# A change to a kernel

A Trainium2 kernel in Tile for eight cores. Each change is traced through the code before it is run; then its result is given, and at the end why.

## The inputs

From the reference program:

~~~python
kernel_name = 'mk_xattn_ffn_d1_seqx_r8_9eff33'
~~~

The reference program's inputs, by name, type and shape, before any split over the cores:

~~~text
x: bfloat16 [4, 256, 256]
ctx_512: bfloat16 [4, 256, 64]
L0_xattn_W0: bfloat16 [8, 64, 32]
L0_xattn_a_self0: bfloat16 [8, 32]
L0_xattn_a_neigh0: bfloat16 [8, 32]
L0_xattn_b0: bfloat16 [8, 32]
L0_xattn_W1: bfloat16 [8, 256, 32]
L0_xattn_a_self1: bfloat16 [8, 32]
L0_xattn_a_neigh1: bfloat16 [8, 32]
L0_xattn_b1: bfloat16 [8, 32]
L0_ffn_attn_norm_w: bfloat16 [256]
L0_ffn_q_w: bfloat16 [2048, 256]
L0_ffn_k_w: bfloat16 [512, 256]
L0_ffn_v_w: bfloat16 [512, 256]
L0_ffn_o_w: bfloat16 [256, 2048]
L0_ffn_q_norm_w: bfloat16 [128]
L0_ffn_k_norm_w: bfloat16 [128]
L0_ffn_ffn_norm_w: bfloat16 [256]
L0_ffn_gate_w: bfloat16 [8, 256]
L0_ffn_wg: bfloat16 [8, 176, 256]
L0_ffn_wu: bfloat16 [8, 176, 256]
L0_ffn_wd: bfloat16 [8, 256, 176]
~~~

## The kernel

This version passes the check below. Parts that the changes do not touch are left out, as marked.

~~~python
import numpy as np
import ml_dtypes
import concourse.bass as bass
from concourse import mybir, dve_ops
from concourse.replica_groups import get_dma_mask_from_physical, logical_to_physical_core_id
from concourse.libnrt import PhysicalAddress
F = mybir.dt.float32
BF = mybir.dt.bfloat16
H16 = mybir.dt.float16
AF = mybir.ActivationFunctionType
ALU = mybir.AluOpType
AX = mybir.AxisListType
def input_shard_spec():
    b = ("core_a", "core_b")
    return {
        "x": (b, "hbm", None),
        "ctx_512": (b, None, None),
        "L0_ffn_q_w": ("hbm", None),
        "L0_ffn_k_w": ("hbm", None),
        "L0_ffn_v_w": ("hbm", None),
        "L0_ffn_o_w": (None, "hbm"),
    }
def _tables():
    freqs = 1.0 / 1000000.0 ** (np.arange(0, 128, 2, dtype=np.float32) / 128)
    ang = np.outer(np.arange(256, dtype=np.float32), freqs).astype(np.float32)
    cos, sin = np.cos(ang), np.sin(ang)
    cT = np.concatenate([cos.T, cos.T], 0)
    sT = np.concatenate([sin.T, sin.T], 0)
    cr = np.concatenate([cos, cos], 1).reshape(2, 128, 128).transpose(1, 0, 2).reshape(128, 256)
    sr = np.concatenate([-sin, sin], 1).reshape(2, 128, 128).transpose(1, 0, 2).reshape(128, 256)
    ident = np.eye(128, dtype=np.float32)
    t = np.arange(128)
    mask = np.where(t[None, :] <= t[:, None], 0.0, -1e30).astype(np.float32)
    iota = np.tile(np.arange(8, dtype=np.float32), (128, 1))
    first = np.concatenate([ident, mask], 1).astype(ml_dtypes.bfloat16)
    return first, np.concatenate([cT, sT, cr, sr, iota], 1).astype(ml_dtypes.bfloat16)
PLAN = [
    ("K0", 0, 1), ("K1", 0, 0), ("hv", 2, -1), ("kn0", 1, -1), ("Q2", 0, 0), ("eps", 2, -1), ("rv", 3, -1),
    ("kn1", 2, -1), ("Q0", 0, 1), ("ksq0", 1, -1), ("ksq1", 2, -1), ("Q1", 0, 2), ("qcp2", 1, -1), ("kra0", 2, -1),
    ("Q3", 0, 0), ("rk1", 3, -1), ("kln", 1, -1), ("qs2", 2, -1), ("krb0", 2, -1), ("qcp0", 1, -1), ("kd0", 2, -1),
    ("krope1", 3, -1), ("qcp1", 1, -1), ("krope0", 2, -1), ("qma0", 2, -1), ("ktr0", 0, 2), ("qcp3", 1, -1),
    ("qs0", 2, -1), ("qmb0", 2, -1), ("kev0", 1, -1), ("qss0", 0, 1), ("V", 0, 2), ("qmb1", 2, -1), ("qn0", 1, -1),
    ("qs1", 2, -1), ("sc0", 0, 1), ("qma1", 2, -1), ("vx", 1, -1), ("qss1", 0, 1), ("kd1", 2, -1), ("sc1", 0, 0),
    ("mx0", 2, -1), ("qn1", 1, -1), ("qs3", 3, -1), ("ktr1", 0, 0), ("sc2", 0, 2), ("nm0", 2, -1), ("mx1", 2, -1),
    ("kev1", 1, -1), ("sc3", 0, 0), ("ex0", 1, -1), ("qmb2", 3, -1), ("qma2", 2, -1), ("nm1", 2, -1), ("mx2", 2, -1),
    ("ex1", 1, -1), ("tr0", 0, 0), ("qma3", 3, -1), ("nm2", 2, -1), ("qss2", 0, 1), ("mx3", 2, -1), ("sc4", 0, 1),
    ("qn2", 1, -1), ("sc5", 0, 2), ("nm3", 2, -1), ("ae0", 2, -1), ("ex3", 1, -1), ("mx4", 2, -1), ("qmb3", 3, -1),
    ("pv0", 0, 0), ("tr1", 0, 1), ("mx5", 2, -1), ("ex2", 1, -1), ("tr3", 0, 0), ("rc0", 2, -1), ("nm4", 2, -1),
    ("nm5", 2, -1), ("ae1", 2, -1), ("sc6", 0, 0), ("ex4", 1, -1), ("ae3", 2, -1), ("sc7", 0, 0), ("mx6", 2, -1),
    ("pv1", 0, 2), ("ex5", 1, -1), ("mx7", 2, -1), ("tr2", 0, 1), ("tr4", 0, 1), ("ae2", 1, -1), ("nm7", 2, -1),
    ("rc1", 2, -1), ("pv3", 0, 2), ("ae4", 2, -1), ("an0", 1, -1), ("nm6", 2, -1), ("an1", 2, -1), ("pv4", 0, 1),
    ("ex7", 1, -1), ("pv2", 0, 1), ("rc3", 2, -1), ("tr5", 0, 0), ("an3", 2, -1), ("tt0", 0, 0), ("tt1", 0, 2),
    ("rc4", 2, -1), ("pde1", 0, 2), ("ex6", 1, -1), ("an4", 2, -1), ("ae5", 2, -1), ("tt3", 0, 1), ("ao0", 2, -1),
    ("ao1", 2, -1), ("tr7", 0, 0), ("ao3", 2, -1), ("tr6", 0, 2), ("rc2", 2, -1), ("ae7", 1, -1), ("pv5", 0, 0),
    ("an2", 2, -1), ("tt4", 0, 0), ("pde2", 0, 0), ("vde1", 2, -1), ("ae6", 1, -1), ("pv7", 0, 1), ("ao4", 1, -1),
    ("rc5", 2, -1), ("pv6", 0, 0), ("ry", 1, -1), ("an5", 2, -1), ("tt2", 0, 2), ("pde0", 0, 2), ("rc7", 2, -1),
    ("ao2", 1, -1), ("an7", 2, -1), ("po0", 0, 0), ("tt5", 0, 1), ("po1", 0, 0), ("y", 3, -1), ("op0", 0, -1),
    ("vde0", 1, -1), ("rc6", 2, -1), ("op1", 0, -1), ("an6", 2, -1), ("op2", 0, -1), ("vde2", 2, -1), ("tt7", 0, 1),
    ("ao5", 1, -1), ("tt6", 0, 2), ("op3", 0, -1), ("ao7", 1, -1), ("op4", 0, -1), ("ao6", 1, -1), ("op5", 0, -1),
    ("op6", 0, -1), ("op7", 0, -1),
]
PLAN_E3 = [
    ("pde3", 0, 0),
]
PLAN2 = [
    ("ha1", 1, -1), ("hid", 2, -1), ("vde3", 1, -1), ("ha0", 2, -1), ("lm", 0, 2), ("sq", 2, -1), ("r3", 3, -1),
    ("pg0", 0, 0), ("mx", 2, -1), ("xh", 3, -1), ("pu0", 0, 0), ("ix", 2, -1), ("pg1", 0, 0), ("d2", 2, -1),
    ("pu1", 0, 0), ("t1", 1, -1), ("if", 2, -1), ("pg2", 0, 1), ("dl", 2, -1), ("pg3", 0, 2), ("t8", 1, -1),
    ("ma", 2, -1), ("pu2", 0, 1), ("th0", 1, -1), ("ms", 2, -1), ("th1", 1, -1), ("md", 2, -1), ("th2", 1, -1),
    ("ea", 2, -1), ("th3", 1, -1), ("cu", 2, -1), ("eb", 2, -1), ("pr0", 2, -1), ("mt0", 0, 0), ("me0", 1, -1),
    ("pr1", 2, -1), ("pu3", 0, 0), ("pr2", 2, -1), ("mt1", 0, 0), ("me1", 1, -1), ("pr3", 2, -1), ("dwa0", 0, 2),
    ("ec", 2, -1), ("mt2", 0, 0), ("me2", 1, -1), ("dn", 2, -1), ("dwb0", 0, -1), ("dn2", 2, -1), ("dwa1", 0, -1),
    ("mt3", 0, 1), ("me3", 2, -1), ("dwb1", 0, -1), ("rd", 2, -1), ("dw2", 0, -1), ("cb", 2, -1), ("dw3", 0, -1),
    ("fo", 2, -1),
]
def kernel(tc, ins, outs):
    nc = tc.nc
    ins = {k: v[tuple(slice(None) for _ in v.shape)] for k, v in ins.items()}
    out = outs[0][:, :, :]
    V, S, G, PE, SP = nc.vector, nc.scalar, nc.gpsimd, nc.tensor, nc.sync
    RG = [list(range(8))]
    t_first, t_rest = _tables()
    const_a = nc.inline_tensor(t_first, name="const_a")
    const_b = nc.inline_tensor(t_rest, name="const_b")
    X = {k.replace("L0_xattn_", "").replace("L0_ffn_", ""): v for k, v in ins.items()}
    with (
        tc.sbuf_pool(name="w", bufs=1) as wp,
        tc.sbuf_pool(name="t", bufs=2) as tp,
        tc.psum_pool(name="ps", bufs=1) as pp,
    ):
        cnt = [0]
        def W(shape, dt=BF, name=None):
            cnt[0] += 1
            return wp.tile(shape, dt, name=name or f"w{cnt[0]}", tag=f"w{cnt[0]}")
        def T(shape, dt, tag, bufs=2):
            return tp.tile(shape, dt, name=tag, tag=tag, bufs=bufs)
        def PZ(shape, dt=F):
            return pp.tile(shape, dt, name="z", tag="z", bufs=4)
        def PB(shape, dt=F):
            return pp.tile(shape, dt, name="b", tag="b", bufs=2)
        def PW(shape, dt=BF):
            return pp.tile(shape, dt, name="wt", tag="wt", bufs=2)
        def PBB(shape):
            return PB(shape, BF)
        def PZ_bf(shape):
            return PZ(shape, BF)
        def ecopy(E, o, i):
            (E.copy if E is S else E.tensor_copy)(o, i)
        S.preload_act_table_set("natural_log_exp_and_others")
        junk = W([128, 256])
        V.memset(junk[:], 0.0)
        ctx = W([128, 2, 128])
        V.memset(ctx[:, :, 64:128], 0.0)
        V.memset(ctx[:, :, 64:65], 1.0)
        W0 = W([128, 8, 32])
        V.memset(W0[64:128], 0.0)
        hsel = W([128, 2], F)
        for arm in tc.SwitchCoreId([mybir.EngineType.DVE]):
# ... lines 119 to 122 left out
        S.dma_start(out=ca[:], in_=const_a[:, :])
# ... lines 124 to 127 left out
        def aload(eng, i, n, k):
            eng.dma_start(out=aas[0:k, i, :], in_=X[n].flatten().partition_broadcast(k))
# ... lines 130 to 133 left out
        S.dma_start(out=W0[64:65].rearrange("p h o -> p (h o)"), in_=X["b0"].flatten().unsqueeze(0))
# ... lines 135 to 143 left out
        wkb = W([128, 128])
        cb = W([128, 1032])
        SP.dma_start(out=cb[:], in_=const_b[:, :])
        cT = cb[:, 0:256]
        sT = cb[:, 256:512]
        cr = cb[:, 512:768].rearrange("p (r d) -> p r d", r=2)
        sr = cb[:, 768:1024].rearrange("p (r d) -> p r d", r=2)
        iota8 = cb[:, 1024:1032]
        kw = W([128, 4, 256])
        SP.dma_start(out=kw[:, 0:2], in_=X["k_w"].rearrange("(j p) d -> p j d", p=128))
# ... lines 154 to 170 left out
        wd = W([128, 2, 4, 384])
        mhalf = W([128, 4], F)
        V.memset(mhalf[:], -0.5)
        eps5 = W([128, 1], F)
        V.memset(eps5[:], 1e-5)
        onec = W([128, 1])
        V.memset(onec[:], 1.0)
# ... lines 178 to 187 left out
        ev2 = W([128, 4, 256])
        vx = W([128, 2, 2, 129])
        G.memset(vx[:, :, :, 128:129], 1.0)
        avg = W([128, 128])
        G.memset(avg[:], 1.0 / 128)
# ... lines 193 to 200 left out
        for w_ in (16, 8, 4, 2):
            G.tensor_tensor(upv[:, :, 0:w_], upv[:, :, 0:w_], upv[:, :, w_ : 2 * w_], ALU.add)
        u1_done = G.tensor_tensor(
            U1[:].rearrange("p i c h -> p (i c h)"), upv[:, :, 0], upv[:, :, 1], ALU.add
        )
        with tc.issue_after(u1_done.ins):
            G.memset(ev[:], 0.0)
            G.memset(ev2[:], 0.0)
            xm1 = W([128, 256], F)
            G.tensor_scalar(xm1[:], x_bf[:], -1.0, None, ALU.add)
        def rsqrt_act(o, i, bias):
            ln = W([128, o.shape[1]], F)
            S.activation(ln[:], i, AF.Ln, bias=bias)
            S.activation(o, ln[:], AF.Exp, scale=-0.5)
        wkvT = W([128, 2, 512])
        wqT = W([128, 2, 1024])
# ... lines 217 to 221 left out
        def tr_kv(c):
            pt = PW([128, 4, 128])
            for j in range(4):
                PE.transpose(pt[:, j, :], kw[:, j, c * 128 : (c + 1) * 128], ident)
            return lambda E: ecopy(E, wkvT[:, c, :], pt[:].rearrange("p j o -> p (j o)"))
        def tr_q(c):
            pt = PW([128, 8, 128])
            for j in range(8):
                PE.transpose(pt[:, j, :], qw[:, j, c * 128 : (c + 1) * 128], ident)
            return lambda E: ecopy(E, wqT[:, c, :], pt[:].rearrange("p j o -> p (j o)"))
        def tr_o(c):
            pt = PW([128, 8, 128])
            for j in range(8):
                PE.transpose(pt[:, j, :], ow[:, c, j * 128 : (j + 1) * 128], ident)
            return lambda E: ecopy(E, owT[:, :, c * 128 : (c + 1) * 128], pt[:])
        def tr_gu(n, PW=PW):
            src, dst = ((wg, wgT), (wu, wuT))[n // 4]
            c = n % 4 // 2
            lo, hi = ((0, 6), (6, 11))[n % 2]
            pt = PW([128, 8, 128])
            for k in range(lo, hi):
                PE.transpose(pt[:, k - lo, :], src[:, k, c * 128 : (c + 1) * 128], ident)
            return lambda E: ecopy(
                E, dst[:, c, lo * 128 : hi * 128], pt[:, 0 : hi - lo, :].rearrange("p k o -> p (k o)")
            )
        def tr_d(i, PW=PW):
            pt = PW([128, 3, 2, 128])
            for k in range(3):
                for c in range(2):
                    PE.transpose(pt[:, k, c, :], wd[:, c, i, 128 * k : 128 * k + 128], ident)
            return lambda E: ecopy(E, wdT[:, 3 * i : 3 * i + 3, :], pt[:].rearrange("p k c o -> p k (c o)"))
        def tr_g(PW=PW):
            pt = PW([128, 2, 8])
            for c in range(2):
                PE.transpose(pt[:, c, :], gw[:, c * 128 : (c + 1) * 128], ident[0:8, 0:8])
            return lambda E: ecopy(E, gT[:], pt[:])
        def peer(arm, rank):
            ph = logical_to_physical_core_id(arm.logical - arm.logical % 8 + rank, arm.node_id_4)
            pa = PhysicalAddress.from_phys(ph, node_id=arm.node_id_4)
            return pa, get_dma_mask_from_physical(arm.pa.phys, ph)
        def peer_mask(arm, src, dst):
            base_ = arm.logical - arm.logical % 8
            ph = [logical_to_physical_core_id(base_ + r, arm.node_id_4) for r in (src, dst)]
            return get_dma_mask_from_physical(*ph)
        def exchange(full, own):
            with tc.collective(replica_groups=RG, shared_outs=[full[:]], sems=1, alternate_barrier_sems=True) as cc:
                (recv,) = cc.sems
                for arm in tc.SwitchCoreId([mybir.EngineType.Pool]):
# ... lines 270 to 285 left out
        ENG = {mybir.EngineType.PE, mybir.EngineType.Activation, mybir.EngineType.DVE}
        with tc.manual_schedule(engines=ENG):
            def warm(n, k=256):
                if n:
                    ps = PW([128, 256], F)
                    for i in range(n):
                        PE.matmul(ps[:, 0:k], junk[:, 0:128], junk[:, 0:k], start=True, stop=True)
            warm(8)
            ident16 = W([128, 128], H16)
            S.copy(ident16[:], ident)
            ident4 = W([128, 128])
            S.activation(ident4[:], ident, AF.Copy, scale=4.0)
            cxT = W([128, 2, 128], H16)
            cxo = W([128, 128], H16)
# ... lines 300 to 302 left out
            V.tensor_copy(cxT[:], pt[:])
            V.tensor_scalar(cxo[:], cxT[:, 0, :], hsel[:, 0:1], None, ALU.mult)
            V.scalar_tensor_tensor(cxo[:], cxT[:, 1, :], hsel[:, 1:2], cxo[:], ALU.mult, ALU.add)
            warm(10)
            pr = W([128, 2, 256])
            with nc.allow_low_precision("bf16 projection vector"):
                for i in (1, 0):
                    V.tensor_tensor(pr[0:64, i], W0[0:64].rearrange("p h o -> p (h o)"), aas[0:64, i], ALU.mult)
                V.tensor_reduce(
                    U0[0:64].rearrange("p i h -> p (i h)"), pr[0:64].rearrange("p i (h o) -> p (i h) o", h=8), AX.X, ALU.add
                )
            st = W([128, 6], F)
# ... lines 315 to 319 left out
            class Gat:
                def __init__(g_, U, n, own, every, f, fin, modes='mmmm'):
                    g_.modes = modes
                    g_.U, g_.n, g_.own, g_.every, g_.f, g_.fin = U, n, own, every, f, fin
                    g_.z, g_.L, g_.nm, g_.p, g_.pt, g_.pT, g_.pv, g_.r, g_.e = ({} for _ in range(9))
                    g_.zs, g_.ri = {}, {}
                def s(g_, g, cs):
                    if g not in g_.z:
                        g_.z[g] = PZ([128, 2, 256])
                    for c in cs:
                        PE.matmul(
                            g_.z[g][:], g_.own[c],
                            g_.U(0, c)[:, 2 * g : 2 * g + 2].unsqueeze(2).to_broadcast([128, 2, 256]),
                            start=(c == 0), stop=False, skip_group_check=True,
                        )
                def cols(g_):
                    pt = PB([128, 8])
                    for c in range(g_.n):
                        PE.matmul(pt[:], g_.own[c], g_.U(0, c), start=(c == 0), stop=(c == g_.n - 1))
                    g_.sb = W([128, 8], F)
                    V.tensor_copy(g_.sb[:], pt[:])
                def w(g_, g):
                    bias = g_.modes[g] != "m"
                    if bias:
                        g_.z[g] = PZ([128, 2, 256])
                    for k in range(2):
                        h = 2 * g + k
                        for c in range(g_.n):
                            PE.matmul(
                                g_.z[g][:, k, :], g_.U(1, c)[:, h : h + 1].to_broadcast([128, 128]), g_.every[c],
                                start=(bias and c == 0), stop=False, skip_group_check=True,
                            )
                def relu(g_, g):
                    L = g_.L[g] = T([128, 2, 256], BF, "gL", 4)
                    z = g_.z[g]
                    if g_.modes[g] == "m":
                        S.activation(L[:], z[:], AF.Relu, scale=4.0)
                        return
                    for k in range(2):
# ... lines 359 to 361 left out
                        else:
                            V.tensor_scalar(L[:, k], z[:, k], s_, 0.0, ALU.add, ALU.max)
                def acc(g_, g):
                    m = ident if g_.modes[g] == "m" else ident4[:]
                    PE.matmul(g_.z[g][:], m, g_.L[g][:], start=False, stop=True, skip_group_check=True)
                def mask(g_, g):
                    z = g_.z[g]
                    g_.zs[g] = [T([128, 256], F, f"gz{k}", 4) for k in range(2)]
                    g_.nm[g] = [T([128, 1], F, f"gnm{k}", 4) for k in range(2)]
                    for k in range(2):
                        V.custom_op(
                            dve_ops.TENSOR_TENSOR_REDUCE_ADD_MIN,
                            out=g_.zs[g][k][:], in0=z[:, k], in1=Bm[:], s0=3.0e38, s1=-0.2, accum_out=g_.nm[g][k][:],
                        )
                def exp(g_, g):
                    g_.p[g] = T([128, 2, 256], H16, "gp", 4)
                    for k in range(2):
                        S.activation(g_.p[g][:, k], g_.zs[g][k][:], AF.Exp, bias=g_.nm[g][k][:], scale=-1.0)
                def tr(g_, g, P=PB):
                    g_.pt[g] = P([128, 4, 128], H16)
                    for k in range(2):
                        for c in range(2):
                            PE.transpose(
                                g_.pt[g][:, 2 * k + c, :], g_.p[g][:, k, c * 128 : (c + 1) * 128], ident16[:]
                            )
                def ev(g_, g, E=V):
                    g_.pT[g] = T([128, 4, 128], H16, "gpT", 4)
                    ecopy(E, g_.pT[g][:], g_.pt[g][:])
                def pvm(g_, q):
                    g_.pv[q] = PZ([128, 4, 33])
                    for k in range(4):
                        for c in range(2):
                            PE.matmul(
                                g_.pv[q][:, k, :], g_.pT[2 * q + k // 2][:, 2 * (k % 2) + c, :],
                                g_.f[:, c, 4 * q + k, :], start=(c == 0), stop=(c == 1),
                            )
                def rec(g_, q):
                    g_.ri[q] = T([128, 4], F, "gri")
                    V.reciprocal(g_.ri[q][:], g_.pv[q][:, :, 32])
                def mul(g_, q):
                    g_.r[q] = T([128, 128], F, "gr")
                    V.tensor_tensor(
                        g_.r[q][:].rearrange("p (h o) -> p h o", h=4), g_.pv[q][:, :, 0:32],
                        g_.ri[q][:].unsqueeze(2).to_broadcast([128, 4, 32]), ALU.mult,
                    )
                def norm(g_, q):
                    g_.rec(q)
                    g_.mul(q)
                def fexp(g_, q):
                    g_.e[q] = T([128, 128], F, "ge")
                    S.activation(g_.e[q][:], g_.r[q][:], AF.Exp)
# ... lines 413 to 423 left out
            def elu0(q):
                rm0[q] = T([128, 128], F, "grm")
                V.tensor_scalar(rm0[q][:], a.r[q][:], 0.0, -1.0, ALU.max, ALU.add)
            def h0(q):
                h0t[q] = T([128, 128], H16, "h0")
                V.scalar_tensor_tensor(h0t[q][:], a.e[q][:], 1.0, rm0[q][:], ALU.min, ALU.add)
            def h0T(q, E):
                pt = PB([128, 128], H16)
                PE.transpose(pt[:], h0t[q][:], ident16[:])
                ecopy(E, hTo[:, q, :], pt[:])
# ... lines 434 to 453 left out
        with tc.manual_schedule(engines=ENG | {mybir.EngineType.Pool}):
# ... lines 455 to 466 left out
            CA = W([128, 2, 128])
            SB = W([128, 2, 128])
# ... lines 469 to 472 left out
            TC = W([128, 256])
            TS = W([128, 256])
# ... lines 475 to 481 left out
            def elu1(q):
                rm0[q] = T([128, 128], F, "grm")
                V.scalar_tensor_tensor(
                    rm0[q][:], b_.r[q][:], 0.0, xm1[:, 128 * q : 128 * q + 128], ALU.max, ALU.add
                )
            def h1(q):
                sl = slice(128 * q, 128 * q + 128)
                V.scalar_tensor_tensor(x1[:, sl], b_.e[q][:], 1.0, rm0[q][:], ALU.min, ALU.add)
            V.tensor_scalar(
                wd[:, :, :, 0:352].rearrange("p c i (e k) -> p c i e k", e=2)[:, :, :, :, 0],
                hT2[:, 0, 0:16].rearrange("p (c i e) -> p c i e", c=2, i=4), 0.0, None, ALU.mult,
            )
            for c in range(2):
# ... lines 495 to 503 left out
            for r in range(2):
                for c in range(2):
                    PE.matmul(
                        pf[:, r, :], hT[:, r, c, :], W1[:, c].rearrange("p h o -> p (h o)"), start=(c == 0), stop=False,
                        skip_group_check=True,
                    )
                if r == 0:
                    b_.acc(3)
                PE.matmul(pf[:, r, :], avg[:], b1[:], start=False, stop=True, skip_group_check=True)
            b_.mask(2), b_.mask(3), b_.tr(0), b_.exp(1), b_.ev(0)
            V.tensor_copy(fx1[:, :, :, 0:32], pf[:].rearrange("p r (h o) -> p r h o", h=8))
# ... lines 515 to 527 left out
            for i in range(4):
                PE.matmul(wb[:], junk[:, 0:128], junk[:], start=True, stop=True)
            V.bn_stats(st2[:, 1], x1[:, 128:256])
            mv2 = W([128, 2], F)
            V.bn_aggr(mv2[:], st2[:])
            hc = W([128, 256])
            msg = W([128, 258])
            v2 = W([128, 1], F)
            pt = [PB([128, 128], BF) for c in range(2)]
            for c in range(2):
                V.tensor_scalar(
                    hc[:, c * 128 : c * 128 + 128], x1[:, c * 128 : c * 128 + 128], mv2[:, 0:1], None, ALU.subtract
                )
                PE.transpose(pt[c][:], hc[:, c * 128 : (c + 1) * 128], ident)
                if c == 0:
                    V.tensor_scalar(v2[:], mv2[:, 1:2], 1.0 + 1e-6, 1e-11, ALU.mult, ALU.add)
            V.tensor_copy(msg[:, 256:257], v2[:])
            V.tensor_tensor(msg[:, 257:258], v2[:], msg[:, 256:257], ALU.subtract)
            S.activation(msg[:, 0:128], pt[0][:], AF.Copy, scale=nwsf[:, 0:1])
            V.tensor_scalar(msg[:, 128:256], pt[1][:], nwsf[:, 1:2], None, ALU.mult)
            ry = W([128, 1], F)
            o1(S), gu3(V)
            hm = W([128, 2, 258])
            exchange(hm, msg[:])
            hnT = hm[:, :, 0:256].rearrange("p r (c n) -> p r c n", c=2)
            gu4 = tr_gu(4)
            gu4(V)
# ... lines 555 to 559 left out
            ksq = W([128, 2, 2], F)
            kln = W([128, 2], F)
            rk = [W([128, 2], F) for g in range(2)]
            ke = W([128, 2], F)
# ... lines 564 to 578 left out
            AT = W([128, 8, 256])
            y = W([128, 256], H16)
            ry = W([128, 1], F)
            ps = {}
            def engine(e):
                return {0: PE, 1: S, 2: V, 3: G}[e]
            def alloc(t, shape, dt=F):
                return (PZ, PB, PW)[t](shape, dt)
            def op_hv(n, E, t):
                V.tensor_tensor(hv[:], hm[:, :, 256], hm[:, :, 257], ALU.add)
            def op_eps(n, E, t):
                V.tensor_scalar(epk[:], hv[:], 1e-6, None, ALU.mult)
                V.tensor_scalar(epq[:], hv[:], 128e-6, None, ALU.mult)
            def op_rv(n, E, t):
                G.tensor_tensor(rv[:], hv[:], mhalf[:, 0:2], ALU.pow)
            def op_K(g, E, t):
                ps["K", g] = alloc(t, [128, 2, 128])
                for r_ in range(2):
                    for c in range(2):
                        PE.matmul(
                            ps["K", g][:, r_], hnT[:, r_, c, :], wkvT[:, c, 128 * g : 128 * g + 128], start=(c == 0),
                            stop=(c == 1), skip_group_check=True,
                        )
            def op_V(n, E, t):
                ps["V"] = alloc(t, [128, 2, 256])
                for r_ in range(2):
                    for c in range(2):
                        PE.matmul(
                            ps["V"][:, r_], hnT[:, r_, c, :], wkvT[:, c, 256:512], start=(c == 0), stop=(c == 1),
                            skip_group_check=True,
                        )
            def op_vx(n, E, t):
                for r_ in range(2):
                    S.activation(
                        vx[:, r_, :, 0:128], ps["V"][:, r_].rearrange("p (g d) -> p g d", g=2), AF.Copy,
                        scale=rv[:, r_ : r_ + 1],
                    )
            def op_ksq(g, E, t):
                for r_ in range(2):
                    sq = T([128, 128], BF, "ksq")
                    if E is V:
                        V.tensor_tensor_reduce(
                            sq[:], kn[g][:, r_], kn[g][:, r_], 1.0, 0.0, ALU.mult, ALU.add, ksq[:, g, r_ : r_ + 1]
                        )
                        continue
                    S.activation(sq[:], ps["K", g][:, r_], AF.Square, accum_out=ksq[:, g, r_ : r_ + 1])
            def op_kln(n, E, t):
                for r_ in range(2):
                    S.activation(
                        kln[:, r_ : r_ + 1], ksq[:, 0, r_ : r_ + 1], AF.Ln, bias=epk[:, r_ : r_ + 1], scale=1.0 / 128
                    )
                S.activation(rk[0][:], kln[:], AF.Exp, scale=-0.5)
            def op_rk(n, E, t):
                G.tensor_scalar(ke[:], ksq[:, 1], 1.0 / 128, None, ALU.mult)
                G.tensor_tensor(ke[:], ke[:], epk[:], ALU.add)
                G.tensor_tensor(rk[1][:], ke[:], mhalf[:, 0:2], ALU.pow)
            def ksrc(g):
                return kn[g][:]
            def op_kra(g, E, t):
                E.tensor_tensor(kro[:, 0, :, g], ksrc(g), CA[:], ALU.mult)
                E.tensor_tensor(km[:, :, g, 0:64], ksrc(g)[:, :, 64:128], SB[:, :, 0:64], ALU.mult)
                E.tensor_tensor(km[:, :, g, 64:128], ksrc(g)[:, :, 0:64], SB[:, :, 64:128], ALU.mult)
            def op_krb(g, E, t):
                E.tensor_tensor(kro[:, 0, :, g], kro[:, 0, :, g], km[:, :, g], ALU.add)
            def op_krope(g, E, t):
                if g:
                    op_kra(g, E, t), op_krb(g, E, t)
                E.tensor_copy(kro[:, 1, :, g, 0:64], kro[:, 0, :, g, 64:128])
                E.tensor_scalar(kro[:, 1, :, g, 64:128], kro[:, 0, :, g, 0:64], -1.0, None, ALU.mult)
            def op_kd(g, E, t):
                for r_ in range(2):
                    E.tensor_scalar(dg[:, g, r_], ident, rk[g][:, r_ : r_ + 1], None, ALU.mult)
            def op_kn(g, E, t):
                ecopy(E, kn[g][:], ps["K", g][:])
            def op_ktr(g, E, t):
                pt = ps["ktr", g] = alloc(t, [128, 2, 256])
                for v_ in range(2):
                    for r_ in range(2):
                        PE.matmul(
                            pt[:, v_, r_ * 128 : r_ * 128 + 128], kro[:, v_, r_, g, :], dg[:, g, r_], start=True, stop=True,
                            skip_group_check=True,
                        )
            def op_kev(g, E, t):
                ecopy(E, kT[:, :, g, :], ps["ktr", g][:])
            def op_Q(j2, E, t):
                pq = ps["Q", j2] = alloc(t, [128, 2, 256])
                for jj in range(2):
                    j = 2 * j2 + jj
                    for c in range(2):
                        PE.matmul(
                            pq[:, jj, :], wqT[:, c, j * 128 : (j + 1) * 128], hnT[:, :, c, :],
                            start=(c == 0), stop=(c == 1),
                        )
            def op_qcp(j2, E, t):
                S.copy(qb[:, 2 * j2 : 2 * j2 + 2], ps["Q", j2][:])
            def op_qma(j2, E, t, m=m1, tab=TC):
                js = slice(2 * j2, 2 * j2 + 2)
                E.tensor_tensor(m[:, js], qb[:, js], tab[:].unsqueeze(1).to_broadcast([128, 2, 256]), ALU.mult)
            def op_qmb(j2, E, t):
                op_qma(j2, E, t, m2, TS)
            def op_qs(j2, E, t):
                js = slice(2 * j2, 2 * j2 + 2)
                if E is S:
                    S.activation(qsq[:, js], qb[:, js], AF.Square)
                else:
                    E.tensor_tensor(qsq[:, js], qb[:, js], qb[:, js], ALU.mult)
            def heads(n):
                return range(2 * n, 2 * n + 2) if n < 2 else range(4, 8)
            def op_qss(n, E, t):
                pt = ps["qss", n] = alloc(t, [128, 2, len(heads(n))])
                for i, j in enumerate(heads(n)):
                    for r_ in range(2):
                        PE.matmul(
                            pt[:, r_, i : i + 1], qsq[:, j, r_ * 128 : (r_ + 1) * 128], onec[:], start=True, stop=True,
                            skip_group_check=True,
                        )
            def op_qn(n, E, t):
                js = slice(heads(n)[0], heads(n)[-1] + 1)
                for r_ in range(2):
                    S.activation(qln[:, r_, js], ps["qss", n][:, r_], AF.Ln, bias=epq[:, r_ : r_ + 1])
                S.activation(rq[:, :, js], qln[:, :, js], AF.Exp, scale=-0.5)
            def op_sc(j, E, t):
                g = j // 4
                sc = ps["sc", j] = alloc(t, [128, 384])
                for v_, m in enumerate((m1, m2)):
                    PE.matmul(sc[:, 0:128], m[:, j, 0:128], kT[:, v_, g, 0:128], start=(v_ == 0), stop=False)
                PE.matmul(sc[:, 0:128], ident, maskd, start=False, stop=True)
                for v_, m in enumerate((m1, m2)):
                    PE.matmul(
                        sc[:, 128:384], m[:, j, 128:256], kT[:, v_, g, :], start=(v_ == 0), stop=False,
                        skip_group_check=True,
                    )
                PE.matmul(sc[:, 256:384], ident, maskd, start=False, stop=True, skip_group_check=True)
            def op_mx(j, E, t):
                mx = ps["mx", j] = T([128, 2], F, "amx", 8)
                V.tensor_reduce(mx[:, 0:1], ps["sc", j][:, 0:128], AX.X, ALU.max)
                V.tensor_reduce(mx[:, 1:2], ps["sc", j][:, 128:384], AX.X, ALU.max)
            def op_nm(j, E, t):
                nb = ps["nb", j] = T([128, 2], F, "anb", 8)
                V.scalar_tensor_tensor(nb[:], ps["mx", j][:], -1.0, rq[:, :, j], ALU.mult, ALU.mult)
            def op_ex(j, E, t):
                p = ps["p", j] = T([128, 384], BF, "ap", 4)
                for r_, (lo, hi) in enumerate(((0, 128), (128, 384))):
                    S.activation(
                        p[:, lo:hi], ps["sc", j][:, lo:hi], AF.Exp, bias=ps["nb", j][:, r_ : r_ + 1],
                        scale=rq[:, r_, j : j + 1],
                    )
            def op_tr(j, E, t):
                pt = ps["tr", j] = alloc(t, [128, 3, 128], BF)
                for a_ in range(3):
                    PE.transpose(pt[:, a_, :], ps["p", j][:, a_ * 128 : (a_ + 1) * 128], ident)
            def op_ae(j, E, t):
                ps["pT", j] = T([128, 3, 128], BF, "apT", 4)
                ecopy(E, ps["pT", j][:], ps["tr", j][:])
            def op_pv(j, E, t):
                g = j // 4
                pT = ps["pT", j]
                pv = ps["pv", j] = alloc(t, [128, 2, 129])
                for r_, a_, sb, st_, sp_ in ((0, 0, 0, True, True), (1, 1, 0, True, False), (1, 2, 1, False, True)):
                    PE.matmul(
                        pv[:, r_, :], pT[:, a_, :], vx[:, sb, g, :], start=st_, stop=sp_, skip_group_check=True
                    )
            def op_rc(j, E, t):
                ps["zi", j] = T([128, 2], F, "azi", 8)
                V.reciprocal(ps["zi", j][:], ps["pv", j][:, :, 128])
            def op_an(j, E, t):
                ps["on", j] = T([128, 2, 128], BF, "aon", 4)
                if E is S:
                    for r_ in range(2):
                        S.activation(
                            ps["on", j][:, r_], ps["pv", j][:, r_, 0:128], AF.Copy, scale=ps["zi", j][:, r_ : r_ + 1]
                        )
                    return
                V.tensor_tensor(
                    ps["on", j][:], ps["pv", j][:, :, 0:128], ps["zi", j][:].unsqueeze(2).to_broadcast([128, 2, 128]),
                    ALU.mult,
                )
            def op_tt(j, E, t):
                pt = ps["tt", j] = alloc(t, [128, 2, 128], BF)
                for r_ in range(2):
                    PE.transpose(pt[:, r_, :], ps["on", j][:, r_, :], ident)
            def op_ao(j, E, t):
                ecopy(E, AT[:, j], ps["tt", j][:].rearrange("p r q -> p (r q)"))
            def op_po(r_, E, t):
                ps["po", r_] = alloc(t, [128, 256])
            def op_op(j, E, t):
                for r_ in range(2):
                    PE.matmul(
                        ps["po", r_][:], AT[:, j, r_ * 128 : (r_ + 1) * 128], owT[:, j, :], start=(j == 0), stop=(j == 7),
                    )
            def op_ry(n, E, t):
                rsqrt_act(ry[:], mv2[:, 1:2], eps5[:])
            def op_y(n, E, t):
                G.tensor_scalar(y[:], x1[:], mv2[:, 0:1], ry[:], ALU.subtract, ALU.mult)
            def op_pgu(n, E, t):
                ps["gu", n] = tr_gu(n, lambda sh: alloc(t, sh, BF))
            def op_vgu(n, E, t):
                ps["gu", n](E)
            def op_pde(n, E, t):
                ps["de", n] = tr_d(n, lambda sh: alloc(t, sh, BF))
            def op_vde(n, E, t):
                ps["de", n](E)
            def op_ptg(n, E, t):
                ps["tg"] = tr_g(lambda sh: alloc(t, sh, BF))
            def op_vtg(n, E, t):
                ps["tg"](E)
            def run(plan, prefix, table):
                for name, e, t in plan:
                    key, n = (name[:-1], int(name[-1])) if name[-1].isdigit() else (name, 0)
                    table[prefix + key](n, engine(e), t)
            ops_ = dict(locals())
            run(PLAN, "op_", ops_)
            pos = W([128, 2, 256], H16)
            S.copy(pos[:, 0], ps["po", 0][:])
            V.tensor_copy(pos[:, 1], ps["po", 1][:])
            dmy = W([128, 1], F)
            S.activation(dmy[:], pos[:, 0, 0:1], AF.Silu)
            ht = [PB([128, 128]) for c in range(2)]
            hp = PW([128, 256], F)
            cs = [slice(128 * c, 128 * c + 128) for c in range(2)]
            PE.matmul(hp[:], ident16[:], y[:], start=True, stop=False)
            for c in range(2):
                PE.matmul(ht[c][:], y[:, cs[c]], ident16[:], start=True, stop=False)
            run(PLAN_E3, "op_", ops_)
            for r_ in range(2):
                PE.matmul(hp[:], dgh[:, r_], pos[:, r_], start=False, stop=(r_ == 1))
                for c in range(2):
                    PE.matmul(ht[c][:], pos[:, r_, cs[c]], dgh[:, r_], start=False, stop=False)
            orecv = W([128, 256], H16)
            with tc.collective(replica_groups=RG, shared_outs=[orecv[:]], sems=1, alternate_barrier_sems=True) as cc:
                (recv,) = cc.sems
                for arm in tc.SwitchCoreId([mybir.EngineType.Pool]):
                    rank = arm.logical % 8
                    pa, m1_ = peer(arm, rank ^ 1)
                    cc.remote_dma_fused(
                        [
                            bass.RemoteDMATransfer(
                                dma_engine_mask=m1_,
                                srcs=[pos[:, (rank ^ 1) % 2]],
                                dsts=[bass.Dst(orecv[:], rid=pa.rid, pnc=pa.pnc, write_sem=recv.sem)],
                            )
                        ]
                    )
                    cc.wait_inc(recv, bin(m1_).count("1"), acquire=[orecv[:]])
            for c in range(2):
                PE.matmul(ht[c][:], orecv[:, cs[c]], ident16[:], start=False, stop=True)
            hid = W([128, 256], H16)
            hsq = W([128, 256], F)
            h2T = W([128, 2, 128], H16)
            vs, r3, d2, t1, den, rden, rr, Zr = (W([128, 1], F) for _ in range(8))
            xh = W([128, 256], F)
            mx8, dl, tn, mkA, mks, mkd, omt, ex, cu = (W([128, 8], F) for _ in range(9))
            ix8 = W([128, 8], mybir.dt.uint32)
            ixf = W([128, 2], F)
            fo = W([128, 256])
            ur = W([128, 1408])
            uc = W([128, 1408])
            gm = W([128, 1408])
            sl = [slice(352 * i, 352 * i + 352) for i in range(4)]
            def x_hid(n, E, t):
                V.tensor_tensor(hid[:], hp[:], orecv[:], ALU.add)
            def x_pde(n, E, t):
                ps["de", n] = tr_d(n, lambda sh: alloc(t, sh, BF))
            def x_vde(n, E, t):
                ps["de", n](E)
            def x_sq(n, E, t):
                V.tensor_tensor_reduce(hsq[:], hid[:], hid[:], 1.0 / 256, 1e-6, ALU.mult, ALU.add, vs[:])
            def x_ha(c, E, t):
                if E is S:
                    S.activation(h2T[:, c, :], ht[c][:], AF.Copy, scale=nwsf[:, 2 + c : 3 + c])
                else:
                    V.tensor_scalar(h2T[:, c, :], ht[c][:], nwsf[:, 2 + c : 3 + c], None, ALU.mult)
            def x_r(n, E, t):
                G.tensor_tensor(r3[:], vs[:], mhalf[:, 0:1], ALU.pow)
            def x_xh(n, E, t):
                G.tensor_tensor(xh[:], x1[:], hid[:], ALU.add)
            def x_lm(n, E, t):
                ps["lm"] = alloc(t, [128, 8])
                for c in range(2):
                    PE.matmul(ps["lm"][:], h2T[:, c, :], gT[:, c, :], start=(c == 0), stop=(c == 1))
            def x_mx(n, E, t):
                V.max(mx8[:], ps["lm"][:])
            def x_d(n, E, t):
                V.tensor_scalar(d2[:], mx8[:, 1:2], mx8[:, 0:1], 0.5, ALU.subtract, ALU.mult)
            def x_dl(n, E, t):
                V.tensor_scalar(dl[:], ps["lm"][:], mx8[:, 0:1], 0.5, ALU.subtract, ALU.mult)
            def x_t(n, E, t):
                o, i = (t1, d2) if n == 1 else (tn, dl)
                S.activation(o[:], i[:], AF.Tanh, scale=r3[:])
            def x_ix(n, E, t):
                V.max_index(ix8[:], mx8[:], ps["lm"][:])
            def x_if(n, E, t):
                V.tensor_copy(ixf[:], ix8[:, 0:2])
            def x_ma(n, E, t):
                V.tensor_scalar(mkA[:], iota8, ixf[:, 0:1], None, ALU.is_equal)
            def x_ms(n, E, t):
                V.scalar_tensor_tensor(mks[:], iota8, ixf[:, 1:2], mkA[:], ALU.is_equal, ALU.add)
            def x_md(n, E, t):
                V.scalar_tensor_tensor(mkd[:], iota8, ixf[:, 1:2], mkA[:], ALU.is_equal, ALU.subtract)
            def x_cu(n, E, t):
                V.scalar_tensor_tensor(cu[:], mkd[:], t1[:], mks[:], ALU.mult, ALU.add)
            def x_ea(n, E, t):
                V.tensor_scalar(omt[:], tn[:], -1.0, 1.0, ALU.mult, ALU.add)
            def x_eb(n, E, t):
                V.reciprocal(omt[:], omt[:])
            def x_ec(n, E, t):
                V.scalar_tensor_tensor(ex[:], tn[:], 1.0, omt[:], ALU.add, ALU.mult, accum_out=Zr[:])
            def x_dn(n, E, t):
                if n == 2:
                    V.tensor_scalar(den[:], den[:], -1e-9, 2.0, ALU.mult, ALU.add)
                else:
                    V.tensor_scalar(den[:], t1[:], 1.0, Zr[:], ALU.subtract, ALU.mult)
            def x_rd(n, E, t):
                V.reciprocal(rden[:], den[:])
            def x_cb(n, E, t):
                V.tensor_tensor(rr[:], rden[:], r3[:], ALU.mult)
            def x_pg(i, E, t, key="pg", wT=wgT):
                pt = ps[key, i] = alloc(t, [128, 352])
                for c in range(2):
                    PE.matmul(pt[:], h2T[:, c, :], wT[:, c, sl[i]], start=(c == 0), stop=(c == 1))
            def x_pu(i, E, t):
                x_pg(i, E, t, "pu", wuT)
            def x_th(i, E, t):
                S.activation(gm[:, sl[i]], ps["pg", i][:], AF.Silu, scale=r3[:])
            def x_uc(i, E, t):
                ecopy(E, ur[:, sl[i]], ps["pu", i][:])
                ps["ur", i] = True
            def experts(i):
                for e_ in (2 * i, 2 * i + 1):
                    yield e_ - 2 * i, slice(176 * e_, 176 * e_ + 176), cu[:, e_ : e_ + 1]
            def x_up(i, E, t):
                for k, es, w in experts(i):
                    S.activation(uc[:, es], ps["pu", i][:, 176 * k : 176 * k + 176], AF.Copy, scale=w)
                ps["ur", i] = True
            def x_us(i, E, t):
                for k, es, w in experts(i):
                    V.tensor_scalar(uc[:, es], ur[:, es], w, None, ALU.mult)
            def x_pr(i, E, t):
                if ("ur", i) in ps:
                    V.tensor_tensor(act[:, i, 0:352], gm[:, sl[i]], uc[:, sl[i]], ALU.mult)
                else:
                    for k, es, w in experts(i):
                        V.scalar_tensor_tensor(
                            act[:, i, 176 * k : 176 * k + 176], ps["pu", i][:, 176 * k : 176 * k + 176], w, gm[:, es],
                            ALU.mult, ALU.mult,
                        )
            def x_mt(i, E, t):
                pt = ps["mt", i] = alloc(t, [128, 3, 128], BF)
                for k in range(3):
                    PE.transpose(pt[:, k, :], act[:, i, 128 * k : 128 * k + 128], ident)
            def x_me(i, E, t):
                ps["aT", i] = T([128, 3, 128], BF, "aT", 4)
                ecopy(E, ps["aT", i][:], ps["mt", i][:])
            def x_dw(i, E, t, ks=range(3)):
                if t >= 0:
                    ps["pd"] = alloc(t, [128, 256])
                for k in ks:
                    PE.matmul(
                        ps["pd"][:], ps["aT", i][:, k, :], wdT[:, 3 * i + k, :], start=(i == 0 and k == 0),
                        stop=(i == 3 and k == 2),
                    )
            def x_dwa(i, E, t):
                x_dw(i, E, t, (0,))
            def x_dwb(i, E, t):
                x_dw(i, E, t, (1, 2))
            def x_fo(n, E, t):
                V.scalar_tensor_tensor(fo[:], ps["pd"][:], rr[:], xh[:], ALU.mult, ALU.add)
            run(PLAN2, "x_", dict(locals()))
        rows = out.flatten_outer_dims()
        SP.dma_start(out=rows[0:128, :], in_=fo[:])
        parts = ((1, 4), (4, 8))
        with tc.collective(replica_groups=RG, shared_outs=[ev[:], ev2[:]], sems=2, alternate_barrier_sems=True) as cc:
            for arm in tc.SwitchCoreId([mybir.EngineType.Pool]):
                rank = arm.logical % 8
# ... lines 953 to 973 left out
~~~

## The check

Each version is built for the chip and then run in the instruction-level simulator with its race detector on. The run must end, and the outputs must be finite and agree with the reference within bounds. A version can fail by a data race, a semaphore race, a deadlock, NaN or inf, wrong values, a read of memory that it has not written, or a refusal by the build. The simulator fills memory that was never written with NaN and refuses most reads of bytes that still belong to an earlier tile. Tile gives a tile its slot at its first write; tiles of one tag take their slots in the order in which the code first writes them, while other ready work may be reordered; a deadlock over slots is found when the kernel is built. The race detector takes semaphore waits and drains, with what follows from them, as order. Queue order serves between TensorE's matmuls and transposes, except in the row-tile case below; on another engine it does not order a compute instruction's write after an earlier compute instruction's read, whatever the distance. It also counts as data races, when nothing orders them, two engines on one PSUM bank and 32-partition quadrant, reads included; two matmuls from different row tiles of one tiling mode into one bank and quadrant; and two Pool instructions in which different Q7 cores both read or both write the same 16 partitions, the cores being counted from each operand's start partition. A wait on an engine's compute instruction covers its earlier compute instructions. Most reads of SBUF or PSUM bytes last written under another tensor's name are refused, padding included.

## Change 1, to the kernel above

~~~diff
--- before.py
+++ after.py
@@ -36,35 +36,37 @@
     return first, np.concatenate([cT, sT, cr, sr, iota], 1).astype(ml_dtypes.bfloat16)
 PLAN = [
     ("K0", 0, 1), ("K1", 0, 0), ("hv", 2, -1), ("kn0", 1, -1), ("Q2", 0, 0), ("eps", 2, -1), ("rv", 3, -1),
-    ("kn1", 2, -1), ("Q0", 0, 1), ("ksq0", 1, -1), ("ksq1", 2, -1), ("Q1", 0, 2), ("qcp2", 1, -1), ("kra0", 2, -1),
-    ("Q3", 0, 0), ("rk1", 3, -1), ("kln", 1, -1), ("qs2", 2, -1), ("krb0", 2, -1), ("qcp0", 1, -1), ("kd0", 2, -1),
-    ("krope1", 3, -1), ("qcp1", 1, -1), ("krope0", 2, -1), ("qma0", 2, -1), ("ktr0", 0, 2), ("qcp3", 1, -1),
-    ("qs0", 2, -1), ("qmb0", 2, -1), ("kev0", 1, -1), ("qss0", 0, 1), ("V", 0, 2), ("qmb1", 2, -1), ("qn0", 1, -1),
-    ("qs1", 2, -1), ("sc0", 0, 1), ("qma1", 2, -1), ("vx", 1, -1), ("qss1", 0, 1), ("kd1", 2, -1), ("sc1", 0, 0),
-    ("mx0", 2, -1), ("qn1", 1, -1), ("qs3", 3, -1), ("ktr1", 0, 0), ("sc2", 0, 2), ("nm0", 2, -1), ("mx1", 2, -1),
-    ("kev1", 1, -1), ("sc3", 0, 0), ("ex0", 1, -1), ("qmb2", 3, -1), ("qma2", 2, -1), ("nm1", 2, -1), ("mx2", 2, -1),
-    ("ex1", 1, -1), ("tr0", 0, 0), ("qma3", 3, -1), ("nm2", 2, -1), ("qss2", 0, 1), ("mx3", 2, -1), ("sc4", 0, 1),
-    ("qn2", 1, -1), ("sc5", 0, 2), ("nm3", 2, -1), ("ae0", 2, -1), ("ex3", 1, -1), ("mx4", 2, -1), ("qmb3", 3, -1),
-    ("pv0", 0, 0), ("tr1", 0, 1), ("mx5", 2, -1), ("ex2", 1, -1), ("tr3", 0, 0), ("rc0", 2, -1), ("nm4", 2, -1),
-    ("nm5", 2, -1), ("ae1", 2, -1), ("sc6", 0, 0), ("ex4", 1, -1), ("ae3", 2, -1), ("sc7", 0, 0), ("mx6", 2, -1),
-    ("pv1", 0, 2), ("ex5", 1, -1), ("mx7", 2, -1), ("tr2", 0, 1), ("tr4", 0, 1), ("ae2", 1, -1), ("nm7", 2, -1),
-    ("rc1", 2, -1), ("pv3", 0, 2), ("ae4", 2, -1), ("an0", 1, -1), ("nm6", 2, -1), ("an1", 2, -1), ("pv4", 0, 1),
-    ("ex7", 1, -1), ("pv2", 0, 1), ("rc3", 2, -1), ("tr5", 0, 0), ("an3", 2, -1), ("tt0", 0, 0), ("tt1", 0, 2),
-    ("rc4", 2, -1), ("pde1", 0, 2), ("ex6", 1, -1), ("an4", 2, -1), ("ae5", 2, -1), ("tt3", 0, 1), ("ao0", 2, -1),
+    ("ry", 3, -1), ("kn1", 2, -1), ("Q0", 0, 1), ("ksq0", 1, -1), ("ksq1", 2, -1), ("Q1", 0, 2),
+    ("qcp2", 1, -1), ("kra0", 2, -1), ("Q3", 0, 0), ("rk1", 3, -1), ("kln", 1, -1), ("qs2", 2, -1),
+    ("krb0", 2, -1), ("qcp0", 1, -1), ("kd0", 2, -1), ("krope1", 3, -1), ("qcp1", 1, -1), ("krope0", 2, -1),
+    ("qma0", 2, -1), ("ktr0", 0, 2), ("qcp3", 1, -1), ("qs0", 2, -1), ("qmb0", 2, -1), ("kev0", 1, -1),
+    ("qss0", 0, 1), ("V", 0, 2), ("qmb1", 2, -1), ("qn0", 1, -1), ("qs1", 2, -1), ("sc0", 0, 1),
+    ("qma1", 2, -1), ("vx", 1, -1), ("qss1", 0, 1), ("kd1", 2, -1), ("sc1", 0, 0), ("mx0", 2, -1),
+    ("qn1", 1, -1), ("qs3", 3, -1), ("ktr1", 0, 0), ("sc2", 0, 2), ("nm0", 2, -1), ("mx1", 2, -1),
+    ("kev1", 1, -1), ("sc3", 0, 0), ("ex0", 1, -1), ("qmb2", 3, -1), ("qma2", 2, -1), ("nm1", 2, -1),
+    ("mx2", 2, -1), ("ex1", 1, -1), ("tr0", 0, 0), ("qma3", 3, -1), ("nm2", 2, -1), ("qss2", 0, 1),
+    ("mx3", 2, -1), ("sc4", 0, 1), ("qn2", 1, -1), ("sc5", 0, 2), ("nm3", 2, -1), ("ae0", 2, -1),
+    ("ex3", 1, -1), ("mx4", 2, -1), ("qmb3", 3, -1), ("pv0", 0, 0), ("tr1", 0, 1), ("mx5", 2, -1),
+    ("ex2", 1, -1), ("tr3", 0, 0), ("rc0", 2, -1), ("nm4", 2, -1), ("nm5", 2, -1), ("ae1", 2, -1),
+    ("sc6", 0, 0), ("ex4", 1, -1), ("ae3", 2, -1), ("sc7", 0, 0), ("mx6", 2, -1), ("pv1", 0, 2), ("ex5", 1, -1),
+    ("mx7", 2, -1), ("tr2", 0, 1), ("tr4", 0, 1), ("ae2", 1, -1), ("nm7", 2, -1), ("rc1", 2, -1), ("pv3", 0, 2),
+    ("ae4", 2, -1), ("an0", 1, -1), ("nm6", 2, -1), ("an1", 2, -1), ("pv4", 0, 1), ("ex7", 1, -1),
+    ("pv2", 0, 1), ("rc3", 2, -1), ("tr5", 0, 0), ("an3", 2, -1), ("tt0", 0, 0), ("tt1", 0, 2), ("rc4", 2, -1),
+    ("pde1", 0, 2), ("ex6", 1, -1), ("an4", 2, -1), ("ae5", 2, -1), ("tt3", 0, 1), ("ao0", 2, -1),
     ("ao1", 2, -1), ("tr7", 0, 0), ("ao3", 2, -1), ("tr6", 0, 2), ("rc2", 2, -1), ("ae7", 1, -1), ("pv5", 0, 0),
-    ("an2", 2, -1), ("tt4", 0, 0), ("pde2", 0, 0), ("vde1", 2, -1), ("ae6", 1, -1), ("pv7", 0, 1), ("ao4", 1, -1),
-    ("rc5", 2, -1), ("pv6", 0, 0), ("ry", 1, -1), ("an5", 2, -1), ("tt2", 0, 2), ("pde0", 0, 2), ("rc7", 2, -1),
-    ("ao2", 1, -1), ("an7", 2, -1), ("po0", 0, 0), ("tt5", 0, 1), ("po1", 0, 0), ("y", 3, -1), ("op0", 0, -1),
-    ("vde0", 1, -1), ("rc6", 2, -1), ("op1", 0, -1), ("an6", 2, -1), ("op2", 0, -1), ("vde2", 2, -1), ("tt7", 0, 1),
-    ("ao5", 1, -1), ("tt6", 0, 2), ("op3", 0, -1), ("ao7", 1, -1), ("op4", 0, -1), ("ao6", 1, -1), ("op5", 0, -1),
-    ("op6", 0, -1), ("op7", 0, -1),
+    ("an2", 2, -1), ("tt4", 0, 0), ("pde2", 0, 0), ("vde1", 2, -1), ("ae6", 1, -1), ("pv7", 0, 1),
+    ("ao4", 1, -1), ("tl", 1, -1), ("rc5", 2, -1), ("pv6", 0, 0), ("an5", 2, -1), ("tt2", 0, 2), ("pde0", 0, 2),
+    ("rc7", 2, -1), ("ao2", 1, -1), ("an7", 2, -1), ("po0", 0, 0), ("tt5", 0, 1), ("po1", 0, 0), ("y", 3, -1),
+    ("op0", 0, -1), ("rc6", 2, -1), ("op1", 0, -1), ("an6", 2, -1), ("vde2", 2, -1), ("vde0", 2, -1),
+    ("tt7", 0, 1), ("ao5", 1, -1), ("tt6", 0, 2), ("op3", 0, -1), ("ao7", 1, -1), ("op4", 0, -1),
+    ("op2", 0, -1), ("ao6", 1, -1), ("op5", 0, -1), ("op6", 0, -1), ("op7", 0, -1),
 ]
 PLAN_E3 = [
     ("pde3", 0, 0),
 ]
 PLAN2 = [
-    ("ha1", 1, -1), ("hid", 2, -1), ("vde3", 1, -1), ("ha0", 2, -1), ("lm", 0, 2), ("sq", 2, -1), ("r3", 3, -1),
-    ("pg0", 0, 0), ("mx", 2, -1), ("xh", 3, -1), ("pu0", 0, 0), ("ix", 2, -1), ("pg1", 0, 0), ("d2", 2, -1),
+    ("ha1", 1, -1), ("ha0", 2, -1), ("lm", 0, 2), ("hid", 1, -1), ("sq", 2, -1), ("r3", 3, -1), ("pg0", 0, 0),
+    ("vde3", 1, -1), ("mx", 2, -1), ("xh", 3, -1), ("pu0", 0, 0), ("ix", 2, -1), ("pg1", 0, 0), ("d2", 2, -1),
     ("pu1", 0, 0), ("t1", 1, -1), ("if", 2, -1), ("pg2", 0, 1), ("dl", 2, -1), ("pg3", 0, 2), ("t8", 1, -1),
     ("ma", 2, -1), ("pu2", 0, 1), ("th0", 1, -1), ("ms", 2, -1), ("th1", 1, -1), ("md", 2, -1), ("th2", 1, -1),
     ("ea", 2, -1), ("th3", 1, -1), ("cu", 2, -1), ("eb", 2, -1), ("pr0", 2, -1), ("mt0", 0, 0), ("me0", 1, -1),
@@ -767,7 +769,10 @@
                         ps["po", r_][:], AT[:, j, r_ * 128 : (r_ + 1) * 128], owT[:, j, :], start=(j == 0), stop=(j == 7),
                     )
             def op_ry(n, E, t):
-                rsqrt_act(ry[:], mv2[:, 1:2], eps5[:])
+                G.tensor_scalar(ry[:], mv2[:, 1:2], 1e-5, None, ALU.add)
+                G.tensor_tensor(ry[:], ry[:], mhalf[:, 0:1], ALU.pow)
+            def op_tl(n, E, t):
+                S.activation(W([128, 1], F)[:], hm[:, 0, 0:1], AF.Silu)
             def op_y(n, E, t):
                 G.tensor_scalar(y[:], x1[:], mv2[:, 0:1], ry[:], ALU.subtract, ALU.mult)
             def op_pgu(n, E, t):
@@ -791,8 +796,6 @@
             pos = W([128, 2, 256], H16)
             S.copy(pos[:, 0], ps["po", 0][:])
             V.tensor_copy(pos[:, 1], ps["po", 1][:])
-            dmy = W([128, 1], F)
-            S.activation(dmy[:], pos[:, 0, 0:1], AF.Silu)
             ht = [PB([128, 128]) for c in range(2)]
             hp = PW([128, 256], F)
             cs = [slice(128 * c, 128 * c + 128) for c in range(2)]
@@ -801,7 +804,7 @@
                 PE.matmul(ht[c][:], y[:, cs[c]], ident16[:], start=True, stop=False)
             run(PLAN_E3, "op_", ops_)
             for r_ in range(2):
-                PE.matmul(hp[:], dgh[:, r_], pos[:, r_], start=False, stop=(r_ == 1))
+                PE.matmul(hp[:], dgh[:, r_], pos[:, r_], start=False, stop=False)
                 for c in range(2):
                     PE.matmul(ht[c][:], pos[:, r_, cs[c]], dgh[:, r_], start=False, stop=False)
             orecv = W([128, 256], H16)
@@ -822,6 +825,7 @@
                     cc.wait_inc(recv, bin(m1_).count("1"), acquire=[orecv[:]])
             for c in range(2):
                 PE.matmul(ht[c][:], orecv[:, cs[c]], ident16[:], start=False, stop=True)
+            PE.matmul(hp[:], ident16[:], orecv[:], start=False, stop=True)
             hid = W([128, 256], H16)
             hsq = W([128, 256], F)
             h2T = W([128, 2, 128], H16)
@@ -836,13 +840,13 @@
             gm = W([128, 1408])
             sl = [slice(352 * i, 352 * i + 352) for i in range(4)]
             def x_hid(n, E, t):
-                V.tensor_tensor(hid[:], hp[:], orecv[:], ALU.add)
+                S.copy(hid[:], hp[:])
             def x_pde(n, E, t):
                 ps["de", n] = tr_d(n, lambda sh: alloc(t, sh, BF))
             def x_vde(n, E, t):
                 ps["de", n](E)
             def x_sq(n, E, t):
-                V.tensor_tensor_reduce(hsq[:], hid[:], hid[:], 1.0 / 256, 1e-6, ALU.mult, ALU.add, vs[:])
+                V.tensor_tensor_reduce(hsq[:], hp[:], hp[:], 1.0 / 256, 1e-6, ALU.mult, ALU.add, vs[:])
             def x_ha(c, E, t):
                 if E is S:
                     S.activation(h2T[:, c, :], ht[c][:], AF.Copy, scale=nwsf[:, 2 + c : 3 + c])
~~~

### Trace

**Step 1. The hunks in order.**
- PLAN: `ry` moves to engine 3 after `rv`. A new `tl` sits on engine 1 after `ao4`. `vde0` moves from S to V after `vde2`. `op2` moves behind `op4`. Tags z, b and wt are touched through the order.
- PLAN2: `hid` moves to S behind `lm`, and `vde3` moves behind `pg0`.
- `op_ry`: two Pool instructions on `ry`, `mv2`, `mhalf`. `op_tl`: a Silu into a fresh `W([128, 1], F)`, reading `hm[:, 0, 0:1]`.
- The `dmy` tile and its Silu are removed.
- `hp`: the `r_ == 1` matmul no longer stops, and a new matmul adds `orecv` through `ident16`.
- `x_hid` becomes `S.copy(hid[:], hp[:])`. `x_sq` now reads `hp` twice.

**Step 2. Is `ry` legal on Pool and ready before `y`?** `G.tensor_scalar(ry[:], mv2[:, 1:2], 1e-5, None, ALU.add)` is followed by a pow with `mhalf[:, 0:1]`. `mv2` comes from `V.bn_aggr`, and `mhalf` from a memset of -0.5. All are SBUF tiles, so Pool's lack of a PSUM port does not matter. Both instructions start at partition 0 and span 128 partitions, so each Q7 core reads what it wrote itself. The value is (var + 1e-5)^-0.5, as before. The second definition of `ry`, a [128, 1] fp32 tile, is the one bound when the closures run. `y` comes much later on the same Pool list and reads `ry` as its scalar. Tile tracks the read-after-write. Closed.

**Step 3. Does `tl` find its operands, and does Silu upset later activations?** `op_tl` is defined before `ops_ = dict(locals())`, so the lookup succeeds. `hm` is filled by `exchange(hm, msg[:])`, partly left out, and `op_hv` and `op_K` read it before `tl`. The output is a private tile that nobody reads. The last Exp in PLAN is `ex6`, ahead of `ae7`, `ae6`, `ao4` and `tl`. Behind `tl`, S runs only `ao2`, `ao5`, `ao7`, `ao6` and the `pos` copy, all copies. The Ln and Exp of the old `ry` are gone. No later instruction in PLAN needs the former table set. Removing `dmy` takes away only a reader of `pos`.

**Step 4. Do the moved evacuations deadlock a slot?** Tag wt has two buffers. Its late writers are `tt1`, `pde1`, `tr6`, `tt2`, `pde0`, `tt6`, then `hp`.
- `tt2` follows `pde1`'s release by `vde1`, which stands earlier on V.
- `pde0` follows `tr6`'s release by `ae6` on S.
- `tt6` follows `tt2`'s release by `ao2`, which stands before `ao5` on S.
- `hp` takes whichever slot is free, `pde0`'s or `tt6`'s; `pde0`'s needs `vde0`. On V that is now behind `rc6`, `an6`, `vde2`. Their inputs `pv6`, `pde2` and `pde0` all stand on PE before `op0`.

So V reaches `vde0` without anything PE issues after `hp`. `tt6` itself needs `an6`, which waits only on `pv6`.

Tag z has four buffers. `pv5`, `tt4`, `pde2`, `pv6` give way to `po0`, `po1`, `pde3`, `pg0`. The releases are `an5`, `ao4`, `vde2`, `an6`, all ahead. Then `pu0` and `pg1` reuse the `po` slots after the `pos` copies, and `pu1` reuses `pde3` after `vde3`.

**Step 5. Does `vde3` on S still let `pu1` start?** S runs `ha1`, `hid`, `vde3`, then `t1`. `hid` needs only the final `hp` matmul, which PE issues before all of PLAN2. So `vde3` does not wait on `pu1`. `lm` in wt takes the other slot. `pg3` takes `hp`'s slot after both `hid` and `sq`, and `sq` is second on V, directly behind `ha0`. `pg2` and `pu2` take the two `ht` slots, freed by `ha1` and `ha0`. No cycle forms.

**Step 6. Is the `op` accumulation intact?** The order is j = 0, 1, 3, 4, 2, 5, 6, 7. Start is at 0, stop at 7, and addition is order-free apart from rounding. `op2` reads `AT[:, 2]`, written by `ao2`, which stands before `op0` in PLAN.

**Step 7. Is the extended `hp` group sound?** `hp` starts with `PE.matmul(hp[:], ident16[:], y[:], start=True, stop=False)`, adds two `dgh` products, then adds `orecv`. All are 128-row, full-column matmuls, 256 fp32 wide, in one bank. The interleaved `ht` groups have their own banks, and live tiles do not share one. `ident16` and `orecv` are both fp16. `orecv` is received under `acquire=[orecv[:]]`, and the `ht` matmuls read it beside this one. The sum equals the former `hp + orecv`.

**Step 8. Do `hid` and `sq` collide on `hp`'s bank?** S copies `hp` while V reads it, both over all four quadrants. Read against read would count as a bank conflict. Both go through the one tile `hp`, and Tile serializes any two engines on the same bank within a tensor. Ordered.

**Step 9. Is `x_sq`'s operand pair legal?** `V.tensor_tensor_reduce(hsq[:], hp[:], hp[:], 1.0 / 256, 1e-6, ALU.mult, ALU.add, vs[:])` takes two tensor inputs, and `hp` is from `PW([128, 256], F)`, so both are PSUM. The Trainium skill, on its PSUM page, says a VectorE instruction may take at most one tensor input from PSUM, and that with two the second is read as zeros with no error reported. These are streams, not pointer scalars, and the instruction is not one of the match pairs exempted. The old line read `hid`, which is SBUF.

Other VectorE uses keep one side in SBUF: `op_ksq` on V reads `kn`, `mask` pairs `z` with `Bm`, and `op_an` pairs `pv` with `zi`.

**Step 10. What follows from zeros?** Each product is hp * 0 = 0, so `vs` = 1e-6 in every row. Then `r3` = (1e-6)^-0.5 = 1000 in place of about 1/rms. `th` computes Silu with scale 1000, `t1` and `tn` saturate their tanh, and `rr` is multiplied by 1000. If the top two logits are close or `tn` reaches 1, `omt` could also become 1/0. But `dl` is at most 0, so `tn` lies in [-1, 0] and `omt` is the reciprocal of a value from 1 to 2, which is finite. `den` is (t1 - 1) * Zr, with `Zr` at least 1 from the top logit, so it is nonzero. The outputs are finite and wrong.

**Step 11. Weighing.** Slots, tables, accumulation and bank order hold. The one fault is `x_sq` with two PSUM inputs. By the stated behaviour it raises nothing and spoils `r3` in every row. A refusal at the build is the next likeliest form, since the operand pair is against the rule. A pass is possible if the second read is carried out in full. The forecast is wrong values.

Verdict before the run: it gives wrong values (chance of passing: 27 in 100).

### Result

The version was refused by the build.

~~~text
AssertionError: custom_op TENSOR_TENSOR_REDUCE: in0 and in1 are both PSUM; copy one to SBUF first
~~~

## Trying a fix

Step 9 found the pair: in0 and in1 of the refused TENSOR_TENSOR_REDUCE are the two `hp[:]` operands of `x_sq`, both PSUM. To keep this op, the repair must supply an SBUF operand. `hid`, which `S.copy(hid[:], hp[:])` fills earlier in PLAN2, already is one, so no further copy is needed.

~~~diff
--- before.py
+++ after.py
@@ -847,5 +847,5 @@
                 ps["de", n](E)
             def x_sq(n, E, t):
-                V.tensor_tensor_reduce(hsq[:], hp[:], hp[:], 1.0 / 256, 1e-6, ALU.mult, ALU.add, vs[:])
+                V.tensor_tensor_reduce(hsq[:], hid[:], hid[:], 1.0 / 256, 1e-6, ALU.mult, ALU.add, vs[:])
             def x_ha(c, E, t):
                 if E is S:
~~~

Both inputs of `x_sq` are now SBUF, with the fp16 rounding of the original. The new edge makes V wait for `hid` on S, which stands behind `ha1` only and needs the last `hp` matmul, issued before PLAN2; no cycle forms. `pg3` then needs `hp` released by `hid` alone. The remaining risk is a fault elsewhere in the change that the build refusal hid, in the `ry`, `tl` or reordered plan entries. A pass is likely. Chance of passing: 90 in 100.

The patched version passed the check.

The run confirms that the refusal is gone and that the `ry`, `tl`, `hp`, `hid` and reordered plan lines pass together; none was tested alone, and the patched version was not run on a chip. The patch removes the fault itself: neither input of `x_sq` is in PSUM any longer. It takes back one line of the change: `x_sq` again reads `hid`, so it must follow the S copy. The other printed lines show no second place to mend.

## Why change 1 failed

The deciding rule, at most one PSUM tensor input to a VectorE instruction, stands on the PSUM page of the Trainium skill; that the build enforces it for this op comes from the message. `hp` is PSUM because `PW` takes its tile from `pp`, which is `tc.psum_pool(name="ps", bufs=1)`. Before the change, `x_sq` read the SBUF tile `hid[:]` twice, and that protected it.

On a chip. The build refuses this version, so no program exists and nothing reaches a chip.

The trace in hindsight. Step 9 found the line, the two PSUM operands and the rule. Steps 10 and 11 then forecast the silent form of the failure: "By the stated behaviour it raises nothing", with a build refusal only "the next likeliest form". That took the page's sentence about what the hardware reports as if it also described the builder. The check's own list of failures names "a refusal by the build", and both operands' memory space is known when the instruction is created, from `PW` and `psum_pool`. A rule decidable there should have ranked first as a refusal. The chance of 27 was also too high for an operand pair already known to break the rule.

Step 10's arithmetic describes a program that was never built. One line of it is also wrong by the code: it takes `den` as (t1 - 1) * Zr, but `dn2` then rewrites it as `den` * -1e-9 + 2, so `rd` inverts a value near 2; it is still finite.

The patched version ran the plan orders, `ry`, `tl` and the extended `hp` group of steps 2 to 7 together and passed. It did not exercise step 8, because `x_sq` no longer reads `hp`. For the same reason step 5's release of `hp` "after both `hid` and `sq`" now rests on `hid` alone.

To carry over. When a change moves a tensor input of a VectorE instruction to PSUM, trace all its tensor inputs to their pools; pointer scalars do not count, and the match pairs are exempt. Two inputs in PSUM break the rule. Where the build checks it, as the message shows for this op, the result is a refusal by the build rather than wrong values.
